# A change to a kernel

A Trainium2 kernel in raw Bass. Each change is traced through the code before it is run; then its result is given, and at the end why.

## The inputs

From the reference program:

~~~python
kernel_name = 'mk_xattn_seq_d4_seqx_r8_132c3b'
~~~

The reference program's inputs, by name, type and shape:

~~~text
x: float32 [16, 56, 256]
ctx_1024: float32 [16, 1500, 128]
pos_1xS: int32 [1, 56]
mask_BxS_ik0: int32 [16, 56]
mask_BxS2_bk0: bool [16, 1500]
L0_xattn_ln_in_w: float32 [256]
L0_xattn_ln_post_attn_w: float32 [256]
L0_xattn_ln_post_cross_w: float32 [256]
L0_xattn_v_qkv: float32 [256, 768]
L0_xattn_l_qkv: float32 [256, 768]
L0_xattn_v_dense: float32 [256, 256]
L0_xattn_l_dense: float32 [256, 256]
L0_xattn_cq_w: float32 [256, 128]
L0_xattn_ckv_w: float32 [128, 256]
L0_xattn_cdense_w: float32 [128, 256]
L0_xattn_v_gate: float32 [256, 688]
L0_xattn_v_up: float32 [256, 688]
L0_xattn_v_down: float32 [688, 256]
L0_xattn_l_gate: float32 [256, 688]
L0_xattn_l_up: float32 [256, 688]
L0_xattn_l_down: float32 [688, 256]
L1_xattn_W_mem: float32 [256, 128]
L1_xattn_W_gate: float32 [256, 512]
L1_xattn_b_gate: float32 [256]
L1_xattn_norm_w: float32 [256]
L2_xattn_ln_q_g: float32 [256]
L2_xattn_ln_q_b: float32 [256]
L2_xattn_Wq: float32 [256, 1024]
L2_xattn_Wkv: float32 [128, 2048]
L2_xattn_Wo: float32 [1024, 256]
L2_xattn_attn_gate: float32 [1]
L2_xattn_ln_ff_g: float32 [256]
L2_xattn_ln_ff_b: float32 [256]
L2_xattn_W1: float32 [256, 1024]
L2_xattn_W2: float32 [1024, 256]
L2_xattn_ff_gate: float32 [1]
L3_xattn_ln_q_g: float32 [256]
L3_xattn_ln_q_b: float32 [256]
L3_xattn_Wq: float32 [256, 1024]
L3_xattn_Wkv: float32 [128, 2048]
L3_xattn_Wo: float32 [1024, 256]
L3_xattn_attn_gate: float32 [1]
L3_xattn_ln_ff_g: float32 [256]
L3_xattn_ln_ff_b: float32 [256]
L3_xattn_W1: float32 [256, 1024]
L3_xattn_W2: float32 [1024, 256]
L3_xattn_ff_gate: float32 [1]
~~~

## The kernel

This version passes the check below. Parts that the changes do not touch are left out, as marked.

~~~python
from contextlib import ExitStack
import numpy as np
import concourse.bass as bass
from concourse import mybir
F32 = mybir.dt.float32
BF16 = mybir.dt.bfloat16
F16 = mybir.dt.float16
I32 = mybir.dt.int32
U8 = mybir.dt.uint8
ALU = mybir.AluOpType
ACT = mybir.ActivationFunctionType
AX_X = mybir.AxisListType.X
# ... lines 13 to 15 left out
T = B * S
HT = T // 2
HB = B // 2
# ... lines 19 to 32 left out
INNER, FF = HEADS * HDX, 4 * D
XT = INNER // P
# ... lines 35 to 44 left out
SHIFT = UP * UP
# ... lines 46 to 93 left out
class Evacuations:
# ... lines 95 to 97 left out
    def add(self, tag, engine):
        k = len(self.order)
        old = self.order[k - self.BANKS] if k >= self.BANKS else None
        self.at[tag] = (k, k % self.BANKS, engine, self.count[engine] + 1, old)
        self.order.append(tag)
        self.count[engine] += 1
def schedule():
    ev = Evacuations()
    for m in range(3 * KD):
        ev.add(("qkv", 0, m), "dve")
    for name, m in SECOND_HALF:
        ev.add((name, 0 if name == "turn" else 1, m), "dve")
    for m in TURNED:
        ev.add(("turn", 1, m), "dve")
    for h in range(2):
        for m in range(KD):
            ev.add(("dense0", h, m), "dve")
    for h in range(2):
        ev.add(("cq", h), "dve")
    for h in range(2):
        for m in range(KD):
            ev.add(("cdense", h, m), "dve")
    for h in range(2):
        for m in range(MT):
            ev.add(("gate", h, m), "dve")
            ev.add(("up", h, m), "dve")
    for h in range(2):
        for m in range(KD):
            ev.add(("down", h, m), "dve")
    for h in range(2):
        ev.add(("q1", h), "act")
    for h in range(2):
        for m in range(KD):
            ev.add(("mc", h, m), "act")
    for h in range(2):
        for m in range(KD):
# ... lines 134 to 145 stand in the diff
        for h in range(2):
            for m in range(FF // P):
                ev.add(("ff1", l, h, m), "act")
            for m in range(KD):
                ev.add(("ff2", l, h, m), "dve")
    return ev
def half(h):
    return slice(h * HT, (h + 1) * HT)
def build(nc, a, out):
    ctx = ExitStack()
    with ctx:
        def sb(name, shape, dt=F32):
            return ctx.enter_context(nc.sbuf_tensor(name, shape, dt))
        bias_rows = nc.dram_tensor("bias_rows", (B, NK), BF16).ap()
        sems = {}
        def sem(name):
            if name not in sems:
                sems[name] = ctx.enter_context(nc.semaphore(name))
            return sems[name]
        ev = schedule()
        _, where = constants()
        nconst = max(e for _, e in where.values())
        psum = ctx.enter_context(nc.psum_tensor("psum", [P, 8, 512], F32))
        bank = [psum[:, i, :] for i in range(8)]
        const = sb("const", [P, nconst])
        K = {n: const[:, s:e] for n, (s, e) in where.items()}
# ... lines 172 to 177 left out
        XA = sb("XA", [P, KD, T])
# ... lines 179 to 182 left out
        WA = sb("WA", [P, 8960])
# ... lines 184 to 214 left out
        s_causal = probs[0][:, 0:HT // 2].bitcast(BF16)
        s_ident = probs[0][:, HT // 2:HT // 2 + P // 2].bitcast(BF16)
        s_some = [t[:, :, 0:S] for t in s_p]
        s_split = [t.rearrange("p (m h) k -> p m h k", m=2) for t in s_some]
        s_bank = [psum[:, lo:lo + 2, 0:HT].rearrange("p m (h k) -> p m h k", h=8) for lo in (4, 6)]
# ... lines 220 to 227 left out
        m_flat = XA[:, :, :].rearrange("p k t -> p (k t)")
# ... lines 229 to 252 left out
        y_sofar = XA[:, 0, 0:QH]
# ... lines 254 to 270 left out
        z_raw = XA[:, 0, 0:2 * GC].rearrange("p (x h s) -> p x h s", x=2, h=4)
        z_half = XA[:, 0, 2 * GC:3 * GC].rearrange("p (x h s) -> p x h s", x=2, h=2)
        z_few = XA[:, 0, 3 * GC:3 * GC + 2 * S].rearrange("p (x s) -> p x s", x=2)
        x_wq = WA[:, 0:2048].rearrange("p (k m) -> p k m", k=KD)
        x_wkT = WA[:, 2048:3072].rearrange("p (m c) -> p m c", m=XT)
        x_wv = WA[:, 4096:5120]
        x_wo = WA[:, 5120:7168].rearrange("p (k m) -> p k m", k=XT)
        y_mask = WA[:, 3072:3072 + SLOTS * CKP // 2].bitcast(BF16).rearrange("p (s n) -> p s n", s=SLOTS)
        y_masked = (XA[:, 1, 0:CKP].bitcast(BF16)
# ... lines 280 to 292 left out
        masktf = R[:, 13960:13960 + B * NT]
        posf, onehot = R[:, 13760:13760 + S], R[:, 13820:13820 + S]
        QS = R[:, 0:7168].bitcast(F16).rearrange("p (g b n) -> p g b n", b=B, g=QG)
        KS = R[:, 7168:7168 + 4 * NK].bitcast(F16).rearrange("p (s g k) -> p s g k", s=2, g=QG)
        rows = R[:, :].rearrange("p (b h s) -> p b h s", b=B, h=HEADS)
        hv = R[:, 0:MT * T].rearrange("p (m t) -> p m t", m=MT)
        hl = R[:, MT * T:2 * MT * T].rearrange("p (m t) -> p m t", m=MT)
        hid = R[:, 0:(FF // P) * T].rearrange("p (m t) -> p m t", m=FF // P)
        def vector(name, k, l=None):
            return vec[:, VECTORS.index(name), k:k + 1]
        def xvec(which, k, l):
            i = VECTORS.index(f"L{l + 2}_xattn_ln_q_g") + which
            return vec[:, i, k:k + 1]
        def wait_alone(eng, name, value):
            eng.wait_ge(sem(name), value)
            eng.sem_inc(sem("waits_alone"), 1)
        def wait_at(eng, name, value):
            if isinstance(value, int):
                eng.wait_ge(sem(name), value)
            else:
                wait_alone(eng, name, value)
        def emptied(eng, tag):
            n, bk, engine, count, old = ev.at[tag]
            eng.wait_ge(sem("emptied_" + engine), count)
        def take(eng, tag):
            n, bk, engine, count, old = ev.at[tag]
# ... lines 319 to 324 stand in the diff
            if b == 0 and t < 2:
                at = (2 * t + 2, 2 * t + 3)
            else:
                at = (4 + t,)
            return [(b + 1 + k // UNITS, k % UNITS) for k in at if b + 1 + k // UNITS < B]
        FIRST_KEYS, FIRST_VALUES, FIRST_UNITS = (4, 5, 2), (3, 6, 7), (0, 4, 2)
        KEYS_BEHIND = {3: 0, 6: 1, 9: 2}
        WARM = 12
        COOL = 3
        EARLY = 4
        VALUES_AT = {0: (0, 0), 1: (0, 1), 2: (1, 0), 3: (1, 1), 4: (2, 0), 5: (2, 1)}
        KEYS_AT = {6: (0, 0), 7: (0, 1), 9: (1, 0), 10: (1, 1), 11: (2, 0), 12: (2, 1)}
        TURN_AT = 8
        SUMS = NT - 3
        ADDED = NT - SUMS
        KR = 3 * GR + QG
        HALF = HEADS * S // 2
        PARTS = 2 * KT
        EXTRA = 49
        def over_batches(eng, step):
            with eng.Fori(0, B // SLOTS - 1) as i:
                for s in range(SLOTS):
                    step(SLOTS * i + s, s, True, True, True, True)
            for s in range(SLOTS):
                step(B - SLOTS + s, s, s < 3, s < 2, s < 1, True)
        def chunk_word(eng, b):
# ... lines 351 to 372 left out
        def _(sp):
# ... lines 374 to 417 left out
            for part, some in enumerate((slice(0, EARLY), slice(EARLY, B))):
                for g in range(QG):
                    for j, src in enumerate((z_dh, z_dl, z_dh)):
                        load(QS[j * GR:(j + 1) * GR, g, some, :],
                             src[g * GR:(g + 1) * GR, some].rearrange("p b h s -> p b (h s)"), f"z_queries{part}")
# ... lines 423 to 430 left out
            emptied(sp, ("cdense", 1, 1))
# ... lines 432 to 434 left out
            def attention_weights(l):
                load(x_wq, a["x_wq"][bass.ds(l, 1)].rearrange("o (k p) m -> p (o k) m", p=P), "xatt_in")
                src = a["x_wkT"][bass.ds(l, 1)].rearrange("o (m j d) c -> j d (o m) c", j=2, d=HDX)
                for j in range(2):
                    load(x_wkT[HDX * j:HDX * (j + 1)], src[j], "xatt_in")
# ... lines 440 to 454 left out
            emptied(sp, ("down", 1, 1))
# ... lines 456 to 469 left out
            def gated(walk):
                for l in range(2):
# ... lines 472 to 484 left out
                    else:
                        emptied(sp, ("ff2", 0, 1, 1))
# ... lines 487 to 504 left out
                for h in range(2):
                    emptied(sp, ("ff2", 1, h, KD - 1))
# ... lines 507 to 510 left out
        def _(pool):
# ... lines 512 to 541 left out
            def divide(b):
# ... lines 543 to 546 left out
                nc.gpsimd.tensor_tensor(z_half, z_own[:, :, 0:2, :], z_own[:, :, 2:4, :], ALU.add)\
# ... lines 548 to 551 left out
                nc.gpsimd.tensor_tensor(z_few, z_half[:, :, 0, :], z_half[:, :, 1, :], ALU.add)\
                    .then_inc(sem("z_one_each"), 1)
            def quotient(b):
                pool.wait_ge(sem("z_inverted"), b + 1)
                nc.gpsimd.tensor_tensor(XA[:, 1, b * S:(b + 1) * S], z_few[:, 0, :], z_few[:, 1, :], ALU.mult)\
                    .then_inc(sem("z_done"), 1)
            pool.wait_ge(sem("z_queries1"), STACKED)
            for b in range(B):
# ... lines 560 to 563 left out
                for t in range(1, SUMS + 1):
# ... lines 565 to 568 left out
                    nc.gpsimd.tensor_tensor(z_sum[b % 2][0:TK, :], first[0:TK, :], z_p[t % 4][0:TK, :], ALU.add)\
# ... lines 570 to 574 left out
            emptied(pool, ("cdense", 1, 1))
            emptied(pool, ("q1", 1))
# ... lines 577 to 584 left out
            def gated(walk):
                for l in range(2):
# ... lines 587 to 624 left out
                    emptied(pool, ("q", l, 1, XT - 1))
# ... lines 626 to 629 left out
        def _(act):
# ... lines 631 to 640 left out
            def roots(tag, eps):
                for h in range(2):
                    act.wait_ge(sem(tag + "_var"), h + 1)
                    nc.scalar.activation(std[:, half(h)], bank[6 + h][:, 0:HT], ACT.Sqrt,
                                         bias=eps[:, :]).then_inc(sem(tag + "_std"), 1)
            def square(tag, l, h):
                act.wait_ge(sem(tag + "_centred"), 2 * l + h + 1)
                nc.scalar.activation(XB[:, :, half(h)], XN[:, :, half(h)], ACT.Square).then_inc(sem(tag + "_sq"), 1)
            def root(tag, l, h):
                act.wait_ge(sem(tag + "_var"), 2 * l + h + 1)
                nc.scalar.activation(std[:, half(h)], bank[5 + 2 * h][:, 0:HT], ACT.Sqrt, bias=eps5[:, :])\
                    .then_inc(sem(tag + "_std"), 1)
            def copy(tag, dst, func=ACT.Copy, rows=P, **kw):
                src = take(act, tag)
                nc.scalar.activation(dst, src[0:rows, 0:HT], func, **kw).then_inc(sem("emptied_act"), 1)
            def high_query(h, head, l):
                src = take(act, ("qk", l, h, head))
                nc.scalar.activation(y_q[:, HB * h:HB * (h + 1), 0, head * S:(head + 1) * S],
                                     src[:, 0:HT].rearrange("p (b s) -> p b s", b=HB), ACT.Copy, scale=UP)\
# ... lines 660 to 662 left out
            def sa_stage(i):
                h, p = i // (HB // 2), i % 2
                if i == 0:
                    emptied(act, ("qkv", 0, 5))
                elif i == HB // 2:
                    emptied(act, ("qkv", 1, 5))
# ... lines 669 to 677 left out
            def sa_exps(i):
                act.wait_ge(sem("sa_shifted"), i + 1)
                nc.scalar.activation(s_some[i % 2], s_some[i % 2], ACT.Exp, scale=float(HD0) ** -0.5)\
# ... lines 681 to 720 left out
            squares("n2", lambda e, h: emptied(e, ("dense0", h, 1)), X)
            roots("n2", eps6)
            act.sem_inc(sem("z_probs"), 2)
            def shifts(b):
                act.wait_ge(sem("z_turned"), b + 1)
                turned = bank[7][3 * GR:KR, 0:GC].rearrange("p (g n) -> p g n", g=1).to_broadcast([QG, QG, GC])
                nc.scalar.activation(QS[3 * GR:KR, :, b, :], turned, ACT.Copy, scale=1.0 / SHIFT)\
                    .then_inc(sem("z_shifts"), 1)
            def high_keys(b, c, bk=7):
# ... lines 730 to 733 left out
                nc.scalar.activation(z_kh[b % 2][:, c * PC:(c + 1) * PC], bank[bk][:, 0:PC], ACT.Copy, scale=UP)\
# ... lines 735 to 742 left out
            def exps(b, t):
# ... lines 744 to 754 left out
                nc.scalar.activation(z_p[t % 4][0:TK, :].rearrange("p (k n) -> p k n", k=2), psum[0:TK, s:s + 2, 0:2 * GC],
                                     ACT.Exp, scale=float(CHD0) ** -0.5 / (UP * UP)).then_inc(sem("z_probs"), 1)
# ... lines 757 to 764 left out
            for h in range(2):
                emptied(act, ("cq", h))
            for h in range(4):
                last = nc.scalar.activation(z_dh[:, :, h, :], XA[:, 0, :].rearrange("p (b s) -> p b s", b=B), ACT.Copy,
                                            scale=K["quad"][:, h:h + 1])
# ... lines 770 to 794 left out
            squares("n3", lambda e, h: emptied(e, ("cdense", h, 1)), X)
            roots("n3", eps6)
            for h in range(2):
                for m in range(MT):
                    emptied(act, ("gate", h, m))
                    g = XN[0:P if m < MT - 1 else MR, m % 2, half(h)]
                    nc.scalar.activation(g, g, ACT.Silu).then_inc(sem("silu"), 1)
            for h in range(2):
                copy(("q1", h), XA[:, 0, half(h)], scale=float(D) ** -0.5)
# ... lines 804 to 828 left out
                m_turned(i, 2)
                if i > 0:
                    m_back(i - 1)
            m_back(HB - 1)
            for h in range(2):
                for m in range(KD):
                    copy(("mc", h, m), XA[:, m, half(h)])
            for h in range(2):
                for m in range(KD):
                    copy(("mgate", h, m), XN[:, m, half(h)], func=ACT.Sigmoid, bias=vector("L1_xattn_b_gate", m))
            squares("n4", lambda e, h: e.wait_ge(sem("fused"), h + 1), XN)
            roots("n4", eps6)
            act.wait_ge(sem("table_ready"), 1)
            more = entry(act, T_MORE, MORE)
            def queries(l, h, between):
                for m in range(XT):
                    for j in range(2):
                        high_query(h, 2 * m + j, l)
                    if m in between:
                        between[m]()
            def hidden(l, h, between):
                for m in range(FF // P):
                    copy(("ff1", l, h, m), hid[:, m, half(h)], func=ACT.Gelu)
                    if m in between:
                        between[m]()
            def gated(walk):
# ... lines 855 to 861 stand in the diff
                        nc.scalar.activation(y_pT[t][0:TK, g * HALF:(g + 1) * HALF], bank[2 + u % 3][0:TK, 0:HALF], ACT.Exp,
                                             bias=y_bias[0:TK, bass.ds(b * NT + c * KT + t, 1)], scale=1.0 / SHIFT)\
                            .then_inc(sem("x2_expd"), 1)
                    following = [None]
                    def step(b, s, nxt, nxt2, nxt3, several):
                        c = chunk_word(act, b)[2] if several or b == 0 else following[0]
                        for u in range(PARTS):
                            if u == 3 and nxt and not several:
                                following[0] = chunk_word(act, b + 1)[2]
                            wait_at(act, "x2_st", PARTS * (l * B + b) + u + 1)
                            if u == 0:
                                wait_at(act, "x2_pv", PARTS * (l * B + b) + PARTS)
                                wait_at(act, "x2_dsum", 2 * (l * B + b) + 2)
                            exps(u, b, c)
                        def extra(x, i):
                            c = entry(act, T_LIST + i * B + b, CHUNKS - 1)
                            extra_step(act, x, 22)
                            nc.scalar.activation(y_alpha[0:PR, :], y_step[0:PR, :], ACT.Exp, scale=1.0 / SHIFT)\
                                .then_inc(sem("x2_extra"), 1)
                            for u in range(PARTS):
                                extra_step(act, x, 29 + 3 * u)
                                t, g = u // 2, u % 2
                                nc.scalar.activation(y_pT[t][0:TK, g * HALF:(g + 1) * HALF], bank[2 + u % 3][0:TK, 0:HALF],
                                                     ACT.Exp, bias=y_bias[0:TK, bass.ds(b * NT + c * KT + t, 1)],
                                                     scale=1.0 / SHIFT).then_inc(sem("x2_extra"), 1)
                            extra_step(act, x, EXTRA)
# ... lines 888 to 895 left out
                    square("nf", l, 0)
                    root("nf", l, 0)
                    hidden(l, 0, {2: lambda: square("nf", l, 1), 3: lambda: root("nf", l, 1)})
                    hidden(l, 1, {2: lambda: square("nq", 1, 0), 3: lambda: root("nq", 1, 0)} if l == 0 else {})
            both_ways(act, more, gated)
        @block.vector
        def _(dve):
# ... lines 903 to 911 left out
            def inc_empty(ins):
                ins.then_inc(sem("emptied_dve"), 1)
# ... lines 914 to 938 left out
            def by_expert(tag, h):
                for k in range(KD):
                    last = V.tensor_tensor(XA[:, k, half(h)], XN[:, k, half(h)], vm[:, half(h)], ALU.mult)
                then(last)
                for k in range(KD):
                    last = V.tensor_tensor(XB[:, k, half(h)], XN[:, k, half(h)], XA[:, k, half(h)], ALU.subtract)
                last.then_inc(sem(tag), 1)
            def add_to_x(tag, m, h, gate=None):
                src = take(dve, tag)
                if gate is None:
                    inc_empty(V.tensor_tensor(X[:, m, half(h)], X[:, m, half(h)], src[:, 0:HT], ALU.add))
                else:
                    inc_empty(V.scalar_tensor_tensor(X[:, m, half(h)], src[:, 0:HT], gate, X[:, m, half(h)],
                                                     ALU.mult, ALU.add))
# ... lines 953 to 958 left out
            def leave(h, m):
                src = take(dve, ("qkv", h, m))
                inc_empty(V.tensor_tensor(qkv[:, m, half(h)], src[:, 0:HT], std[:, half(h)], ALU.mult))
# ... lines 962 to 982 left out
            then(V.tensor_scalar(none, any1, -1.0, 1.0, ALU.mult, ALU.add))
            then(V.tensor_scalar(go, any4, none, None, ALU.max))
            then(V.tensor_reduce(many, go, AX_X, ALU.add))
            V.memset(small[ONE_AT:ONE_AT + 1, 14:15], 1.0)
            for c in range(1, CHUNKS):
                then(V.tensor_tensor(place[:, c:c + 1], place[:, c - 1:c], go[:, c - 1:c], ALU.add))
            for m in range(4, 3 * KD):
                leave(0, m)
            for j in range(CHUNKS):
# ... lines 992 to 997 left out
                then(V.tensor_reduce(small[0:B, 16 + j:17 + j], numbered, AX_X, ALU.add))
            then(V.tensor_scalar(maskf[0:B, :], maskf[0:B, :], -1.0, BIG, ALU.add, ALU.mult))
# ... lines 1000 to 1004 left out
            by_seq = lambda ap: ap.rearrange("p (b s) -> p b s", b=HB)
            turns = [0]
            def rotate(h, m):
# ... lines 1008 to 1012 left out
                inc_empty(V.tensor_tensor(by_seq(other), by_seq(src[:, 0:HT]), bs(sinT), ALU.mult))
            def rotated(h, m):
                other, own = XN[:, m % 2, half(h)], qkv[:, m, half(h)]
                then(V.tensor_tensor(by_seq(own), by_seq(own), bs(cosT), ALU.mult))
                emptied(dve, ("turn", h, m))
                V.tensor_tensor(own, own, other, ALU.add).then_inc(sem("rotated"), 1)
# ... lines 1019 to 1028 left out
            def sa_total(i):
                dve.wait_ge(sem("sa_exp"), i + 1)
                then(V.tensor_reduce(s_sum, s_some[i % 2], AX_X, ALU.add))
# ... lines 1032 to 1053 left out
            then(V.tensor_scalar(masktf[0:TK, :], masktf[0:TK, :], -1.0, BIG / 0.125, ALU.add, ALU.mult))
# ... lines 1055 to 1080 left out
            emptied(dve, ("dense0", 1, 1))
            weigh("n2", "L0_xattn_ln_post_cross_w")
            inverse_roots("n2")
            for h in range(2):
                src = take(dve, ("cq", h))
                inc_empty(V.scalar_tensor_tensor(XA[:, 0, half(h)], src[:, 0:HT], UP, std[:, half(h)],
# ... lines 1087 to 1110 left out
            for h in range(2):
                emptied(dve, ("cq", h))
            then(V.tensor_copy(z_qh, XA[:, 0, :]))
            then(V.tensor_tensor(z_ql, XA[:, 0, :], z_qh, ALU.subtract))
# ... lines 1115 to 1144 left out
            emptied(dve, ("cdense", 1, 1))
# ... lines 1146 to 1152 left out
            for h in range(2):
                for m in range(MT):
# ... lines 1155 to 1157 left out
                    inc_empty(V.tensor_tensor(g, src[0:r, 0:HT], std[0:r, half(h)], ALU.mult))
                    src = take(dve, ("up", h, m))
                    dve.wait_ge(sem("silu"), MT * h + m + 1)
                    then(V.tensor_tensor(g, g, src[0:r, 0:HT], ALU.mult))
                    V.tensor_tensor(hv[0:r, m, half(h)], g, std_v[0:r, half(h)], ALU.mult)
                    inc_empty(V.tensor_tensor(hl[0:r, m, half(h)], g, std_l[0:r, half(h)], ALU.mult))
# ... lines 1164 to 1189 left out
            for h in range(2):
                for m in range(KD):
                    emptied(dve, ("mgate", h, m))
                    then(V.tensor_tensor(XN[:, m, half(h)], XN[:, m, half(h)], XA[:, m, half(h)], ALU.mult))
                    last = V.tensor_tensor(XN[:, m, half(h)], XN[:, m, half(h)], X[:, m, half(h)], ALU.add)
                last.then_inc(sem("fused"), 1)
            dve.wait_ge(sem("fused"), 2)
            more = entry(dve, T_MORE, MORE)
            V.memset(y_sum, 1.0).then_inc(sem("x2_first_sum"), 1)
            def centre(tag, l, h):
                dve.wait_ge(sem(tag + "_mean"), 2 * l + h + 1)
                for k in range(KD):
                    last = V.tensor_tensor(XN[:, k, half(h)], X[:, k, half(h)], bank[4 + 2 * h][:, 0:HT], ALU.subtract)
                last.then_inc(sem(tag + "_centred"), 1)
            def inverse_root(tag, l, h, part):
                dve.wait_ge(sem(tag + "_std"), 2 * l + h + 1)
                at = slice(h * HT + part * HT // 2, h * HT + (part + 1) * HT // 2)
                then(V.reciprocal(std[:, at], std[:, at]))
            def scale(tag, l, h, g, b):
                for k in range(KD):
                    last = V.tensor_tensor(XN[:, k, half(h)], XN[:, k, half(h)], std[:, half(h)], ALU.mult)
                then(last)
                for k in range(KD):
                    last = V.tensor_scalar(XN[:, k, half(h)], XN[:, k, half(h)], xvec(g, k, l), xvec(b, k, l),
                                           ALU.mult, ALU.add)
                last.then_inc(sem(tag + "_ready"), 1)
            def norm(tag, l, h, g, b):
                centre(tag, l, h)
                for part in range(2):
# ... lines 1219 to 1244 stand in the diff
                    dve.wait_ge(sem("wo_ready"), 4 * l + 2 * h + m + 1)
                    V.scalar_tensor_tensor(X[:, m, half(h)], bank[4 + 2 * h + m][:, 0:HT], gates[:, 2 * l:2 * l + 1],
                                           X[:, m, half(h)], ALU.mult, ALU.add).then_inc(sem("attended"), 1)
                dve.wait_ge(sem("attended"), 4 * l + 2 * h + 2)
            def fed_forward(l, h):
                for m in range(KD):
                    add_to_x(("ff2", l, h, m), m, h, gates[:, 2 * l + 1:2 * l + 2])
                emptied(dve, ("ff2", l, h, KD - 1))
            def normalised(h):
                then(V.reciprocal(std[:, half(h)], std[:, half(h)]))
            def fused_scale(h):
                for k in range(KD):
                    last = V.scalar_tensor_tensor(X[:, k, half(h)], XN[:, k, half(h)], vector("L1_xattn_norm_w", k),
                                                  std[:, half(h)], ALU.mult, ALU.mult)
                last.then_inc(sem("n4_ready"), 1)
            steps = list(step)
            def gated(walk):
                step[:] = steps
                for h in range(2):
                    dve.wait_ge(sem("n4_std"), h + 1)
                    normalised(h)
                    if h == 1:
                        centre("nq", 0, 0)
                    fused_scale(h)
                dve.wait_ge(sem("n4_ready"), 2)
                dve.wait_ge(sem("gates_ready"), 1)
                dve.sem_inc(sem("block_done"), 1)
                for part in range(2):
# ... lines 1273 to 1280 stand in the diff
                            .then_inc(sem("x2_rowmax"), 1)
                    def early(*js):
                        return lambda: [maximum(0, 0, j, 6) for j in js]
                    queries(l, 1, {0: early(0), 1: early(1), 2: early(2), 3: early(3), 4: early(4), 5: early(5),
                                   6: early(6, 7)})
                    def masked_maximum(b, s, j):
                        if j == 0:
                            dve.wait_ge(sem(f"x2_mask{s}"), 16 * (B // SLOTS * l + b // SLOTS + 1 - (l + 1) * (s == 0)))
                        dve.wait_ge(sem("x2_scores"), PAIRS * (l * B + b) + j + 1)
                        V.tensor_tensor_reduce(y_masked[0:PR, j % 2, 0:CK], bank[j % 2][0:PR, 0:CK], y_mask[0:PR, s, 0:CK], 1.0, -3e38,
                                               ALU.add, ALU.max, y_max[s % 2][0:PR, j:j + 1])\
                            .then_inc(sem("x2_rowmax"), 1)
                    def denominators(k):
                        wait_at(dve, "x2_dn", l * (B + 1) + k + 1)
                        V.tensor_copy(y_den[:, bass.ds(k, 1), :].rearrange("p b n -> p (b n)"), bank[7][:, 0:HALF])\
                            .then_inc(sem("x2_den"), 1)
                        wait_at(dve, "x2_den", l * (B + 1) + k + 2)
                    def invert(k, g):
                        part = y_den[:, bass.ds(k, 1), g * HALF // 2:(g + 1) * HALF // 2].rearrange("p b n -> p (b n)")
                        V.reciprocal(part, part).then_inc(sem("x2_inverted"), 1)
                    def add_tiles(b):
                        wait_at(dve, "x2_expd", PARTS * (l * B + b) + 4 + 3)
                        V.tensor_tensor(y_sum[0:TK, :], y_pT[0][0:TK, :], y_pT[1][0:TK, :], ALU.add)\
                            .then_inc(sem("x2_dsum"), 1)
                    def add_last(b):
                        wait_at(dve, "x2_expd", PARTS * (l * B + b) + PARTS + 3)
                        wait_at(dve, "x2_dsum", 2 * (l * B + b) + 3)
                        V.tensor_tensor(y_sum[0:TK, :], y_sum[0:TK, :], y_pT[2][0:TK, :], ALU.add)\
                            .then_inc(sem("x2_dsum"), 1)
                    def batch(b, s, nxt, nxt2, nxt3, several):
# ... lines 1311 to 1323 left out
                        def extra(x, i):
# ... lines 1325 to 1349 left out
                            for g in range(2):
                                V.tensor_tensor(bank[5 + g][:, 0:HALF], bank[5 + g][:, 0:HALF],
                                                y_sofar[:, g * HALF:(g + 1) * HALF], ALU.add)
                            for t in range(KT):
                                V.tensor_tensor(y_sum[0:TK, :], y_sum[0:TK, :], y_pT[t][0:TK, :], ALU.add)\
# ... lines 1355 to 1360 left out
                    projected(l, 1, {1: lambda: centre("nf", l, 0), 4: lambda: inverse_root("nf", l, 0, 0),
                                     5: lambda: inverse_root("nf", l, 0, 1), 6: lambda: scale("nf", l, 0, 2, 3)})
                    norm("nf", l, 1, 2, 3)
                    fed_forward(l, 0)
                    if l == 0:
                        norm("nq", 1, 0, 0, 1)
# ... lines 1367 to 1369 left out
        def _(pe):
            pe.sem_inc(sem("x2_pv"), PARTS)
            pe.sem_inc(sem("x2_extra"), 1)
            def product(tag, parts):
                n, bk, engine, count, old = ev.at[tag]
                if old is not None:
                    emptied(pe, old)
                for i, (w, m) in enumerate(parts):
                    mm = pe.matmul(bank[bk][0:w.shape[-1], 0:HT], w, m, start=(i == 0), stop=(i == len(parts) - 1))
                mm.then_inc(sem("acc_ready"), 1)
            def features(w, m, width=P):
                return w[:, m * P:m * P + width]
            def average(tag, what, src, ready, sq=None):
                for h in range(2):
                    ready(h)
                    for k in range(KD):
                        mm = pe.matmul(bank[6 + h][:, 0:HT], mean, sq[h][:, k] if sq else src[:, k, half(h)], start=(k == 0),
# ... lines 1387 to 1391 left out
            def half_mean(tag, h):
                for k in range(KD):
                    mm = pe.matmul(bank[4 + 2 * h][:, 0:HT], mean, X[:, k, half(h)], start=(k == 0), stop=(k == KD - 1))
                mm.then_inc(sem(tag + "_mean"), 1)
            def half_variance(tag, l, h):
                pe.wait_ge(sem(tag + "_sq"), 2 * l + h + 1)
                for k in range(KD):
                    mm = pe.matmul(bank[5 + 2 * h][:, 0:HT], mean, XB[:, k, half(h)], start=(k == 0), stop=(k == KD - 1))
                mm.then_inc(sem(tag + "_var"), 1)
# ... lines 1401 to 1403 left out
            def projection(h, m):
                product(("qkv", h, m), [(features(w_qkv[:, x, k], m), src[:, k, half(h)])
                                        for x, src in enumerate((XA, XB)) for k in range(KD)])
# ... lines 1407 to 1418 left out
            def turn(h, m):
                emptied(pe, ("qkv", h, m))
                product(("turn", h, m), [(K["turn"], qkv[:, m, half(h)])])
            def sa_scores(i):
# ... lines 1423 to 1430 left out
                for m in range(2):
                    pe.matmul(bank[lo + m][:, 0:HT], s_ident, s_causal, start=True, stop=False)
                    for bb in range(2):
                        mm = pe.matmul(bank[lo + m][QP * bb:QP * bb + QP, 0:HT], s_q[p][:, bb, m, :],
                                       s_k[p][:, bb, m, :, 0:S], start=False, stop=True)
                mm.then_inc(sem("sa_scores"), 1)
            def sa_values(i):
                if i == 0:
                    emptied(pe, ("turn", 1, 2))
# ... lines 1440 to 1447 left out
            def sa_turned(i):
                pe.wait_ge(sem("sa_probs"), i + 1)
                if i == 0:
                    emptied(pe, ("turn", 1, 0))
# ... lines 1452 to 1457 left out
            def sa_attended(i):
                pe.wait_ge(sem("sa_pT"), i + 1)
                pe.wait_ge(sem("sa_vbd"), i + 1)
                if i == 0:
                    emptied(pe, ("turn", 1, 1))
# ... lines 1463 to 1497 left out
            for h in range(2):
                pe.wait_ge(sem("experts2"), h + 1)
                for m in range(KD):
                    product(("dense0", h, m), [(features(w_dense[:, x, k], m), src[:, k, half(h)])
                                               for x, src in enumerate((XA, XB)) for k in range(KD)])
            variance("n2")
            for h in range(2):
                pe.wait_ge(sem("n2_ready"), h + 1)
                product(("cq", h), [(w_cq[:, k], XN[:, k, half(h)]) for k in range(KD)])
# ... lines 1507 to 1589 left out
            for m in range(KD):
                emptied(pe, ("dense0", 1, m))
# ... lines 1592 to 1598 left out
            for h in range(2):
                emptied(pe, ("cq", h))
# ... lines 1601 to 1652 left out
            for h in range(2):
                for m in range(KD):
                    product(("cdense", h, m), [(features(w_cd, m), XA[:, 1, half(h)])])
            variance("n3")
            pe.wait_ge(sem("mlp_in"), 128)
            for h in range(2):
                pe.wait_ge(sem("experts3"), h + 1)
                for m in range(MT):
                    r = P if m < MT - 1 else MR
                    for g, name in enumerate(("gate", "up")):
                        product((name, h, m), [(features(w_gu[:, 2 * g + x, k], m, r), src[:, k, half(h)])
                                               for x, src in enumerate((XA, XB)) for k in range(KD)])
            for h in range(2):
                emptied(pe, ("up", h, MT - 1))
                for m in range(KD):
                    product(("down", h, m), [
# ... lines 1669 to 1672 left out
            for h in range(2):
                emptied(pe, ("down", h, 1))
                product(("q1", h), [(m_w[:, k], X[:, k, half(h)]) for k in range(KD)])
            emptied(pe, ("q1", 1))
# ... lines 1677 to 1721 left out
                m_attended(i, 0)
                m_turned(i, 2)
                m_attended(i, 1)
                m_attended(i, 2)
            m_back(HB - 1)
            pe.wait_ge(sem("m_kept"), HB)
            for h in range(2):
                for m in range(KD):
                    product(("mc", h, m), [(features(m_wT, m), XB[:, 0, half(h)])])
            for h in range(2):
                emptied(pe, ("mc", h, 1))
                for m in range(KD):
                    product(("mgate", h, m), [(features(m_gate[:, k], m), X[:, k, half(h)]) for k in range(KD)]
                            + [(features(m_gate[:, KD + k], m), XA[:, k, half(h)]) for k in range(KD)])
            pe.wait_ge(sem("table_ready"), 1)
            more = entry(pe, T_MORE, MORE)
            variance("n4")
            warm(4, 10)
            pe.wait_ge(sem("ones_ready"), 1)
            pe.wait_ge(sem("x2_first_sum"), 1)
            def query_mean(l, h):
                if l == 0:
                    pe.wait_ge(sem("n4_ready"), h + 1)
                else:
                    emptied(pe, ("ff2", 0, h, KD - 1))
# ... lines 1747 to 1766 stand in the diff
                            mm = pe.matmul(bank[bk][HDX * j:HDX * (j + 1), 0:HT],
# ... lines 1768 to 1781 stand in the diff
                pe.wait_ge(sem("attended"), 4 * l + 2 * h + 2)
                half_mean("nf", h)
            def hidden(l, h, between):
                pe.wait_ge(sem("nf_ready"), 2 * l + h + 1)
                for m in range(FF // P):
                    product(("ff1", l, h, m), [(features(x_w1[:, k], m), XN[:, k, half(h)]) for k in range(KD)])
                    if m in between:
                        between[m]()
                emptied(pe, ("ff1", l, h, FF // P - 1))
                for m in range(KD):
                    product(("ff2", l, h, m), [(features(x_w2[:, k], m), hid[:, k, half(h)]) for k in range(FF // P)])
            def gated(walk):
                query_mean(0, 0)
                warm(5, 3)
                half_variance("nq", 0, 0)
# ... lines 1797 to 1803 stand in the diff
                            return pe.matmul(bk, y_q[:, b, 0, j * PR:(j + 1) * PR], y_k[:, s, 0, 0:CK],
                                             start=True, stop=True)
                        pe.matmul(bk, y_q[:, bass.ds(b, 1), 0, j * PR:(j + 1) * PR]
                                  .rearrange("p b n -> p (b n)"), y_k[:, s, 0, 0:CK], start=True, stop=False)
                        return pe.matmul(bk, selb[:, :, :].rearrange("p b m -> p (b m)")[:, bass.ds(b * PR, PR)],
                                         biasb[:, bass.ds(c * CK, CK)], start=False, stop=True)
                    def maxima(b, s, c, j, first=0):
                        if j == 0:
                            wait_at(pe, "x2_split", l * B + b + 1)
                        wait_at(pe, "x2_rowmax", PAIRS * (l * B + b) + j + 1)
                        scores_of(b, s, c, j, first).then_inc(sem("x2_scores"), 1)
                    c = chunk_word(pe, 0)[2]
                    def early(*js):
                        return lambda: [maxima(0, 0, c, j, 6) for j in js]
                    queries(l, 1, {0: early(0), 1: early(1), 2: early(2), 3: early(3), 4: early(4), 5: early(5),
                                   6: early(6, 7)})
                    def turned_scores(b, s, u, shifted=None):
                        t, g = u // 2, u % 2
                        dst, at = bank[2 + u % 3][0:TK, 0:HALF], slice(t * TK, (t + 1) * TK)
                        q = [y_q[:, bass.ds(b, 1), x, g * HALF:(g + 1) * HALF].rearrange("p b n -> p (b n)") for x in range(2)]
                        pe.matmul(dst, y_k[:, s, 0, at], q[0], start=True, stop=False)
                        pe.matmul(dst, y_k[:, s, 0, at], q[1], start=False, stop=False)
                        pe.matmul(dst, y_k[:, s, 1, at], q[0], start=False, stop=False)
                        if shifted is not None:
                            wait_at(pe, "x2_diag", shifted)
                        return pe.matmul(dst, minusb[0:PR, 0:TK], y_diag[s % 2][0:PR, g * HALF:(g + 1) * HALF],
# ... lines 1830 to 1897 left out
                    emptied(pe, ("qk", l, 1, HEADS - 1))
# ... lines 1899 to 1905 left out
                    projected(l, 1, {1: lambda: forward_mean(l, 0), 3: lambda: half_variance("nf", l, 0)})
                    pe.wait_ge(sem("xff_in"), 32 * l + 32)
                    hidden(l, 0, {1: lambda: forward_mean(l, 1), 4: lambda: half_variance("nf", l, 1)})
                    if l == 0:
                        hidden(l, 1, {1: lambda: query_mean(1, 0), 4: lambda: half_variance("nq", 1, 0)})
# ... lines 1911 to 1913 left out
def arrange(x, ctx_1024, pos_1xS, mask_BxS_ik0, mask_BxS2_bk0, **w):
# ... lines 1915 to 1938 left out
    arrays["x_wkT"] = both("Wkv", lambda v: v[:, :INNER].T)
# ... lines 1940 to 1953 left out
~~~

## The check

Each version is built for the chip and then run in the instruction-level simulator with its race detector on. The run must end, and the outputs must be finite and agree with the reference within bounds. A version can fail by a data race, a semaphore race, a deadlock, NaN or inf, wrong values, a read of memory that it has not written, or a refusal by the build. The simulator fills memory that was never written with NaN and refuses most reads of bytes that still belong to an earlier tile.

## Change 1, to the kernel above

~~~diff
--- before.py
+++ after.py
@@ -134,12 +134,11 @@
             ev.add(("mgate", h, m), "act")
     for l in range(2):
         for h in range(2):
-            for m in range(XT + 1):
-                if m < XT:
+            for g in range(XT // 2 + 1):
+                for m in range(2 * g, min(2 * g + 2, XT)):
                     ev.add(("q", l, h, m), "dve")
-                if m >= 1:
-                    for j in range(2):
-                        ev.add(("qk", l, h, 2 * (m - 1) + j), "dve")
+                for head in range(max(4 * g - 4, 0), 4 * g):
+                    ev.add(("qk", l, h, head), "dve")
         for h in range(2):
             for m in range(XT):
                 ev.add(("av", l, h, m), "dve")
@@ -319,6 +318,8 @@
             eng.wait_ge(sem("acc_ready"), n + 1)
             return bank[bk]
         LANDED = 16 * 2
+        def attended_at(m, h):
+            return XA[:, m % 2, half(h if m % 4 < 2 else 1 - h)]
         def entry(eng, col, hi, lo=0):
             return eng.value_load(table[0:1, bass.ds(col, 1)], min_val=lo, max_val=hi)
         def ahead(b, t):
@@ -855,7 +856,8 @@
                 square("nq", 0, 0)
                 root("nq", 0, 0)
                 for l in range(2):
-                    queries(l, 0, {0: lambda: square("nq", l, 1), 2: lambda: root("nq", l, 1)})
+                    square("nq", l, 1)
+                    queries(l, 0, {1: lambda: root("nq", l, 1)})
                     queries(l, 1, {5: lambda: nc.scalar.activation(cmax[:, 0:1], eps6[:, :], ACT.Exp)})
                     def exps(u, b, c):
                         t, g = u // 2, u % 2
@@ -1219,26 +1221,27 @@
                     inverse_root(tag, l, h, part)
                 scale(tag, l, h, g, b)
             def queries(l, h, between):
-                for m in range(XT + 1):
-                    if m < XT:
+                for g in range(XT // 2 + 1):
+                    for m in range(2 * g, min(2 * g + 2, XT)):
                         src = take(dve, ("q", l, h, m))
                         some = (anys[:, HB * h:HB * (h + 1)].rearrange("p (b o) -> p b o", o=1).to_broadcast([P, HB, S]))
-                        inc_empty(V.tensor_tensor(by_seq(XA[:, m % 2, half(h)]), by_seq(src[:, 0:HT]), some, ALU.mult))
-                    if m >= 1:
+                        inc_empty(V.tensor_tensor(by_seq(attended_at(m, h)), by_seq(src[:, 0:HT]), some, ALU.mult))
+                    for k in range(max(2 * g - 2, 0), 2 * g):
                         for j in range(2):
-                            head = 2 * (m - 1) + j
+                            head = 2 * k + j
                             dve.wait_ge(sem("q_high"), 2 * HEADS * l + HEADS * h + head + 1)
                             src = bank[ev.at[("qk", l, h, head)][1]]
                             high, low = (y_q[:, HB * h:HB * (h + 1), x, head * S:(head + 1) * S] for x in range(2))
                             inc_empty(V.scalar_tensor_tensor(low, by_seq(src[:, 0:HT]), UP, high, ALU.mult, ALU.subtract))
-                    if m in between:
-                        between[m]()
+                    for m in range(2 * g, min(2 * g + 2, XT)):
+                        if m in between:
+                            between[m]()
             def projected(l, h, between):
                 dve.wait_ge(sem("x2_inverted"), 2 * ((B + 1) * l + 1 + HB * (h + 1)))
                 for m in range(XT):
                     src = take(dve, ("av", l, h, m))
                     inverse = y_den[:, 1 + HB * h:1 + HB * (h + 1), m * S:(m + 1) * S]
-                    inc_empty(V.tensor_tensor(by_seq(XA[:, m % 2, half(h)]), by_seq(src[:, 0:HT]), inverse, ALU.mult))
+                    inc_empty(V.tensor_tensor(by_seq(attended_at(m, h)), by_seq(src[:, 0:HT]), inverse, ALU.mult))
                     if m in between:
                         between[m]()
                 for m in range(KD):
@@ -1273,8 +1276,8 @@
                     inverse_root("nq", 0, 0, part)
                 scale("nq", 0, 0, 0, 1)
                 for l in range(2):
-                    queries(l, 0, {0: lambda: centre("nq", l, 1), 3: lambda: inverse_root("nq", l, 1, 0),
-                                   4: lambda: inverse_root("nq", l, 1, 1), 5: lambda: scale("nq", l, 1, 0, 1)})
+                    queries(l, 0, {0: lambda: centre("nq", l, 1), 4: lambda: inverse_root("nq", l, 1, 0),
+                                   5: lambda: inverse_root("nq", l, 1, 1), 6: lambda: scale("nq", l, 1, 0, 1)})
                     def maximum(b, p, j, first=0):
                         wait_at(dve, "x2_scores", PAIRS * (l * B + b) + j + 1)
                         V.tensor_reduce(y_max[p][0:PR, j:j + 1], bank[first + j % 2][0:PR, 0:CK], AX_X, ALU.max)\
@@ -1747,20 +1750,19 @@
                 half_mean("nq", h)
             def queries(l, h, between):
                 pe.wait_ge(sem("nq_ready"), 2 * l + h + 1)
-                for m in range(XT + 1):
-                    if m < XT:
+                for g in range(XT // 2 + 1):
+                    for m in range(2 * g, min(2 * g + 2, XT)):
                         product(("q", l, h, m), [(features(x_wq[:, k], m), XN[:, k, half(h)]) for k in range(KD)])
-                    if m >= 1:
-                        emptied(pe, ("q", l, h, m - 1))
+                        if m in between:
+                            between[m]()
+                    for k in range(max(2 * g - 2, 0), 2 * g):
+                        emptied(pe, ("q", l, h, k))
                         for j in range(2):
                             rows_j = slice(HDX * j, HDX * (j + 1))
-                            product(("qk", l, h, 2 * (m - 1) + j),
-                                    [(x_wkT[rows_j, m - 1, :], XA[rows_j, (m - 1) % 2, half(h)])])
-                    if m in between:
-                        between[m]()
+                            product(("qk", l, h, 2 * k + j), [(x_wkT[rows_j, k, :], attended_at(k, h)[rows_j])])
             def projected(l, h, between):
-                for m in range(XT + 1):
-                    if m < XT:
+                for g in range(XT // 2 + 1):
+                    for m in range(2 * g, min(2 * g + 2, XT)):
                         n, bk, engine, count, old = ev.at[("av", l, h, m)]
                         emptied(pe, old)
                         for j in range(2):
@@ -1768,14 +1770,13 @@
                                            x_wv[:, (2 * m + j) * HDX:(2 * m + j + 1) * HDX],
                                            rows[:, HB * h:HB * (h + 1), 2 * m + j, :], start=True, stop=True)
                         mm.then_inc(sem("acc_ready"), 1)
-                    if m in between:
-                        between[m]()
-                    if m >= 1:
-                        k = m - 1
+                        if m in between:
+                            between[m]()
+                    for k in range(max(2 * g - 2, 0), 2 * g):
                         emptied(pe, ("av", l, h, k))
                         for mo in range(KD):
                             mm = pe.matmul(bank[4 + 2 * h + mo][:, 0:HT], features(x_wo[:, k], mo),
-                                           XA[:, k % 2, half(h)], start=(k == 0), stop=(k == XT - 1))
+                                           attended_at(k, h), start=(k == 0), stop=(k == XT - 1))
                             if k == XT - 1:
                                 mm.then_inc(sem("wo_ready"), 1)
             def forward_mean(l, h):
@@ -1797,7 +1798,7 @@
                 warm(7, 10)
                 for l in range(2):
                     pe.wait_ge(sem("xatt_in"), 80 * l + 80)
-                    queries(l, 0, {0: lambda: query_mean(l, 1), 2: lambda: half_variance("nq", l, 1)})
+                    queries(l, 0, {0: lambda: query_mean(l, 1), 4: lambda: half_variance("nq", l, 1)})
                     def scores_of(b, s, c, j, first=0):
                         bk = bank[first + j % 2][0:PR, 0:CK]
                         if c is None:
~~~

### Trace

1. The diff, hunk by hunk.
 - `schedule()`: evacuation order of `q`/`qk` becomes groups of two `q` and four `qk`; this alters bank numbers and counts.
 - New `attended_at(m, h)`: four slots in `XA` instead of two, the second pair in the other half.
 - ACT `gated`: `square("nq", l, 1)` moves before `queries(l, 0)`; `root` goes from key 2 to key 1.
 - DVE `queries`: grouped loop, new slots; `projected`: new slots; inverse roots and scale move to keys 4, 5, 6.
 - PE `queries`/`projected`: grouped loop, `between` directly after each `q` or `av`; `half_variance` moves to key 4.

2. Sizes. `x_wq` has 2048 columns over KD = 2, so INNER is 1024, XT = 8 and there are 16 heads. The loops run g = 0..4. The line giving `BANKS` is left out; means, variances and wo sums use banks 4 to 7, so 4 rotating banks fit.

3. Do the three orders agree?
 - The schedule gives q0 q1 | q2 q3 qk0-3 | q4 q5 qk4-7 | q6 q7 qk8-11 | qk12-15.
 - PE at g = 1 issues q2, q3, then k = 0, 1, which is heads 0-3; at g = 4 no m, and k = 6, 7, heads 12-15.
 - DVE empties q2, q3, then `head = 2 * k + j` = 0..3.
 - ACT takes heads 0..15 in order.
 The `emptied_dve` counts and the `acc_ready` numbers therefore match the tags.

4. Bank waits in `product`. Counting from q0 as 0, qk0 is 4 with old q0; qk2 is 6 with old q2; q4 is 8 with old qk0; qk6 is 12 with old q4. Each old tag precedes in DVE's order and needs only products already issued. No cycle arises from the banks alone.

5. Slots of `attended_at` for h = 0: m = 0, 1 in planes 0, 1 of half 0; m = 2, 3 in half 1; m = 4 returns to m = 0's slot. Can DVE overwrite before PE has read? DVE writes m = 4 after `take`, which waits for q4's `acc_ready`. PE issued q4 after qk0-3. The Trainium skill's TensorE page says matmuls start and complete in program order, so the readers are done. For m = 6, readers qk4-7 are in g = 2 and q6 is in g = 3. From h = 0 to h = 1, m = 0 writes plane 0 of half 1, last held by m = 6, whose reader at g = 4 precedes q(l,1,0). The reads are covered by `emptied(pe, ("q", l, h, k))`.

6. Who else owns half 1 of `XA` while `queries(0, 0)` runs? The `mgate` matmuls read it, but DVE passed `emptied(dve, ("mgate", h, m))`, and DVE's own fusing reads precede `fused` >= 2. For l = 1 the last readers are the wo matmuls of `projected(0, 1)`, and DVE waited for `wo_ready`. `y_masked` and `y_sofar` are used by DVE in the batches, after `queries(l, 1)`; masked maxima wait for later `x2_scores`, issued behind qk15. The printed `z_` views belong to the earlier attention.

7. The moved `square`: does ACT starve DVE? It waits for `nq_centred` 2l+2. DVE runs `centre("nq", l, 1)` after q0 and q1 of g = 0, before any `q_high` wait. Its mean comes from PE right after q0, and q1 follows without needing ACT. For l = 1 `query_mean` waits for ff2 of half 1, which precedes on DVE. ACT is then free for heads 0-3.

8. `root` at ACT key 1 follows head 3 and waits for `nq_var`. PE gives that after q4, whose old is qk0. DVE empties qk0 from head 0's `q_high`, which ACT has supplied. `half_variance` needs `nq_sq`, already issued. DVE's g = 2 waits for heads 4-7, which ACT does after `root`; only then comes `inverse_root` at key 4. The chain closes: q4, variance, root, heads 4-7, inverse roots, scale in g = 3, `nq_ready`.

9. Early maxima in `queries(l, 1)`. PE issues j = 2, 3 before qk0. Two alternating banks imply a starting credit of two on `x2_rowmax`; that line is left out, but the offset `+ j + 1` agrees with it. Then j = 3 needs maximum 1, done by DVE at the end of g = 0. j = 4, 5 come after q4, q5 and need maxima 2, 3, done at the end of DVE's g = 1, after qk0-3 that PE has issued. j = 6, 7 need maxima 4, 5 at the end of g = 2. No cycle. Are the `y_q` columns ready? Batch 0 belongs to h = 0; q(l,1,0) has old qk12, so heads 0, 1 are ready, and by q6 all sixteen are emptied. Banks 6 and 7 are free, because `nq_ready` follows ACT's root.

10. `projected`: av4's old is av0, emptied by DVE without waiting for wo. m = 4 overwrites m = 0's slot after av4's `acc_ready`, which PE issues after k = 0, 1 of g = 1. At h = 1, `half_variance("nf", l, 0)` after av3 needs DVE's centre after av1, whose mean PE issues after av1; no wo matmul of h = 1 is needed. `forward_mean` reuses bank 4 only after `attended`. The wo sums for h = 0 start later than before, so banks 4 and 5 are no more exposed.

11. Remaining waits. Pool's `emptied(pool, ("q", l, 1, XT - 1))` is now met with heads 8-15 pending, formerly 12-15. What it guards is left out; a q tag speaks for `x_wq` and `XN`, whose last read is still q7. `emptied(pe, ("qk", l, 1, HEADS - 1))` remains last in order. `attended_at(k, h)[rows_j]` slices the leading dim of a two-dim pattern, as `x_wkT[HDX * j:HDX * (j + 1)]` does, with rows starting at 0 or 64 on both operands.

12. Weighing. No fault follows from the printed lines. The riskiest new access is DVE's write into the other half of `XA` at m = 2, 3, closed by the in-order `acc_ready` of the `q` and `av` products and by `wo_ready`. What remains open is the hidden starting credit of `x2_rowmax` and Pool's lines. The version should pass.

Verdict before the run: it passes the check (chance of passing: 88 in 100).

### Result

The version passed the check. It also gave the right result on a Trainium2 chip.

## Why change 1 passed

A near version deadlocked:

~~~text
DeadlockException: Deadlock detected!
simulate(): machine quiescent with 39 timeline(s) still parked — deadlock:
  core 0 I-10019: parked on SemWait { wait: SyncWait { sync_type: semaphore, id: 201, ant_name: Some("acc_ready"), wait_mode: sem_ge_imm, wait_value: Some(73), wait_reg: None }, receive_overhead_ns: 8 }
  core 0 I-16433: parked on SemWait { wait: SyncWait { sync_type: semaphore, id: 201, ant_name: Some("acc_ready"), wait_mode: sem_ge_imm, wait_value: Some(72), wait_reg: None }, receive_overhead_ns: 7 }
[cut]
~~~

From that version to this one:

~~~diff
--- before.py
+++ after.py
@@ -857,5 +857,6 @@
                 root("nq", 0, 0)
                 for l in range(2):
-                    queries(l, 0, {0: lambda: square("nq", l, 1), 2: lambda: root("nq", l, 1)})
+                    square("nq", l, 1)
+                    queries(l, 0, {1: lambda: root("nq", l, 1)})
                     queries(l, 1, {5: lambda: nc.scalar.activation(cmax[:, 0:1], eps6[:, :], ACT.Exp)})
                     def exps(u, b, c):
@@ -1276,6 +1277,6 @@
                 scale("nq", 0, 0, 0, 1)
                 for l in range(2):
-                    queries(l, 0, {0: lambda: centre("nq", l, 1), 3: lambda: inverse_root("nq", l, 1, 0),
-                                   4: lambda: inverse_root("nq", l, 1, 1), 5: lambda: scale("nq", l, 1, 0, 1)})
+                    queries(l, 0, {0: lambda: centre("nq", l, 1), 4: lambda: inverse_root("nq", l, 1, 0),
+                                   5: lambda: inverse_root("nq", l, 1, 1), 6: lambda: scale("nq", l, 1, 0, 1)})
                     def maximum(b, p, j, first=0):
                         wait_at(dve, "x2_scores", PAIRS * (l * B + b) + j + 1)
@@ -1798,5 +1799,5 @@
                 for l in range(2):
                     pe.wait_ge(sem("xatt_in"), 80 * l + 80)
-                    queries(l, 0, {0: lambda: query_mean(l, 1), 2: lambda: half_variance("nq", l, 1)})
+                    queries(l, 0, {0: lambda: query_mean(l, 1), 4: lambda: half_variance("nq", l, 1)})
                     def scores_of(b, s, c, j, first=0):
                         bk = bank[first + j % 2][0:PR, 0:CK]
~~~

The easiest place to break was ACT's squaring of the second half, which PE's variance waits for. The printed ACT line `square("nq", l, 1)` now stands before `queries(l, 0, ...)`. It needs only DVE's `centre("nq", l, 1)`, which follows q0 and q1, so PE's `half_variance` wait on `nq_sq` depends on no `qk` product.

In the near version the square ran under key 0, after ACT's heads 0 and 1. PE ran `half_variance` under key 2. In the regrouped loop `between` follows each `q` product at once, so key 2 falls after q2 and ahead of q3 and qk0. PE waited for `nq_sq`; ACT's head 0 waited for qk0, which PE had yet to issue.

After q2 the next `acc_ready` values are q3's and then qk0's, adjacent counts. The two printed waits, 72 and 73, fit DVE at q3 and ACT at qk0. That pairing is likely, as the message names no engine. PE's own wait is in the cut part.

Both the square's move and the variance's move to key 4, after qk0-3, break this cycle; either alone appears enough (not run). The later DVE keys are not in the cycle.

The trace in hindsight. Step 7 decided it: the mean comes after q0, q1 needs no ACT, so the square completes before any head. Step 8 closed the rest: variance after q4, root after head 3, heads 4-7, then the inverse roots.

The counts hold: qk0 is 4, q4 is 8, qk6 is 12, and 24 products per half give q(l,1,0) the old tag qk12. Steps 2 and 4 assumed four rotating banks, step 9 a credit of two on `x2_rowmax`, and step 11 Pool's guarded lines; step 6 took the writer of `y_sofar` unseen. The pass settles in the simulator that none of these breaks the version on the paths it ran, and the right result on the chip agrees.

To carry over. When a product loop is regrouped so that its interleaved callbacks run at another point, list for each callback the semaphore it waits for. Then check that the engine raising it is not first held by a product the waiting engine issues only after that callback.
